# A change to a kernel

A Trainium2 kernel in Tile. Each change is traced through the code before it is run; then its result is given, and at the end why.

## The inputs

The reference program's inputs, by name, type and shape:

~~~text
x: float32 [2, 128, 64, 64]
L0_conv_ln1_w: float32 [128]
L0_conv_w_qkv: float32 [640, 128]
L0_conv_w_dw: float32 [640, 1, 3, 3]
L0_conv_temperature: float32 [4, 1, 1]
L0_conv_w_po: float32 [128, 128]
L0_conv_ln2_w: float32 [128]
L0_conv_w_proj: float32 [128, 128]
L0_conv_b_proj: float32 [128]
L1_conv_w2: float32 [128, 128, 1, 3]
L1_conv_p6w: float32 [1, 128, 7, 1]
L1_conv_w7: float32 [128, 1, 1, 5]
L1_conv_w8: float32 [128, 1, 5, 5]
L1_conv_p9w: float32 [1, 1, 7, 128]
L2_conv_kr_w: float32 [32, 32, 64, 33]
L2_conv_kr_x: float32 [32, 32, 64, 33]
L2_conv_kr_y: float32 [32, 32, 64, 33]
L2_conv_kr_z: float32 [32, 32, 64, 33]
L2_conv_ki_w: float32 [32, 32, 64, 33]
L2_conv_ki_x: float32 [32, 32, 64, 33]
L2_conv_ki_y: float32 [32, 32, 64, 33]
L2_conv_ki_z: float32 [32, 32, 64, 33]
L3_conv_wq: float32 [128, 128]
L3_conv_bq: float32 [128]
L3_conv_wk: float32 [128, 128]
L3_conv_bk: float32 [128]
L3_conv_wv: float32 [128, 128]
L3_conv_bv: float32 [128]
~~~

## The kernel

This version passes the check below. Parts that the changes do not touch are left out, as marked.

~~~python
import math
from contextlib import ExitStack, contextmanager
import numpy as np
import concourse.bass as bass
import concourse.tile as tile
from concourse import mybir
from concourse._compat import with_exitstack
F32 = mybir.dt.float32
AF = mybir.ActivationFunctionType
ALU = mybir.AluOpType
AX = mybir.AxisListType
PSUM = bass.MemoryType.PSUM
B, C, H, W = 2, 128, 64, 64
S = H * W
CH = 512
NCH = S // CH
ROWS = CH // W
NQT = S // 128
FW = W // 2 + 1
FH = H // 2 + 1
FROWS = 4
NF = FROWS * FW
def _blocks():
    f8 = np.float64
    k = {}
    k["ident"] = np.eye(128)
    k["group"] = np.kron(np.eye(32), np.full((4, 4), 0.25))
    k["center"] = np.eye(128) - 1.0 / 128
    k["mean"] = np.full((128, 128), 1.0 / 128)
    first = dict(k)
    k = {}
    ang = 2 * np.pi * np.outer(np.arange(H), np.arange(FH)) / H
# ... lines 33 to 41 stand in the diff
    inv = np.stack([np.concatenate([c, s], 1), np.concatenate([-s, c], 1)], 1).reshape(2 * FW, 2 * W)
    k["inv_w"] = inv
    k["inv_w_mirror"] = inv * np.repeat([1.0, -1.0], W)
    ang = 2 * np.pi * np.outer(np.arange(FH), np.arange(H)) / H
    k["inv_h"] = np.stack([np.cos(ang), -np.sin(ang)], 1).reshape(2 * FH, H) / (H * W)
    second = dict(k)
    k = {}
    sel = np.zeros((2, 128, 64))
# ... lines 50 to 54 left out
    k["upper"] = np.repeat([0.0, 1.0] * 4, 16).reshape(128, 1)
    k["sign"] = 1 - 2 * k["upper"]
    third = dict(k)
    return first, second, third
def _packed(blocks):
    where, at, parts = {}, 0, []
# ... lines 61 to 67 left out
_CONSTS = [_packed(b) for b in _blocks()]
def _load_consts(nc, pool, src, n):
    array, where = _CONSTS[n]
# ... lines 71 to 78 left out
    for n, _ in enumerate(main):
        if n % every == every - 1:
            next(side, None)
    for _ in side:
        pass
def _group_stats(nc, pool, psum_tile, x, cst, eps_t):
    st = pool.tile([128, NCH, 6], F32, tag="gn_st", name="gn_st")
# ... lines 86 to 135 left out
        pt = ps_pool.tile([128, 2, CH], F32, tag="sp", name="ps_maxt")
# ... lines 137 to 142 left out
def _attn_pass(nc, p_pool, ps_pool, acc_pool, blocks, q, k, values, hs, d, nh, done):
    waiting = []
    acc = [None]
    def multiply(qb, kt, p, w):
        if kt == 0 and p == 0:
            acc[0] = acc_pool.tile([128, CH], F32, tag="acc", name="ps_acc")
# ... lines 149 to 159 left out
    for qb in range(NCH):
        qm = blocks[qb % len(blocks)]
        _own_rows(nc, qm, q, slice(qb * CH, (qb + 1) * CH), hs, d + 1, nh)
        for kt in range(NQT):
            for p in range(0, nh, 2):
# ... lines 165 to 173 left out
                w = p_pool.tile([128, 2, CH], F32, tag="weights", name="weights")
                nc.scalar.activation(w, ps, AF.Exp)
                waiting.append((qb, kt, p, w))
                if len(waiting) > 1:
                    multiply(*waiting.pop(0))
                yield
    for x in waiting:
# ... lines 181 to 183 left out
def _layer0_general(ctx, tc, X, a, cst, eps5):
    nc = tc.nc
    HS, D, NH = 64, 32, 2
    one = ctx.enter_context(tc.tile_pool(name="l0_one", bufs=1))
    small = ctx.enter_context(tc.tile_pool(name="l0_small", bufs=2))
# ... lines 189 to 192 left out
    def acc():
        return accp.tile([128, CH], F32, tag="acc", name="ps_acc")
    ident = cst["ident"]
# ... lines 196 to 208 left out
    with tc.tile_pool(name="l0_w", bufs=2) as wp:
# ... lines 210 to 238 left out
        ps = acc()
# ... lines 240 to 258 left out
    for b in range(B):
        x = X[:, b, :]
        with tc.tile_pool(name="l0_xn", bufs=1) as xp, tc.tile_pool(name="l0_ch", bufs=5) as cp:
# ... lines 262 to 376 left out
        with tc.tile_pool(name="l0_p", bufs=3) as pp, tc.tile_pool(name="l0_fin", bufs=5) as cp:
            q_blocks = _zero_blocks(nc, cp, 2, NH, CH, "q_block")
            def attend(t):
                def values(kt, j):
                    return vt[:, kt, t, j : j + 2, :].rearrange("p a d -> p (a d)")
                def done(qb, ac):
# ... lines 383 to 389 left out
                    rows = slice(64 * t, 64 * t + 64)
# ... lines 391 to 403 left out
            for c in range(NCH):
# ... lines 405 to 412 left out
                pz = acc()
                nc.tensor.matmul(pz, w_pr, yn, start=True, stop=True)
                nc.vector.scalar_tensor_tensor(x[:, cols], pz, b_pr, x[:, cols], ALU.add, ALU.add)
def _skewed(first, second, n, depth=1):
    waiting = []
    for i in range(n + depth):
        if i < n:
            waiting.append((i, first(i)))
        if i >= depth:
            second(*waiting.pop(0))
ON_TILES = [(0, s) for s in (0, 1, 3, 4)] + [(1, s) for s in range(4)]
@with_exitstack
def _layer1(ctx, tc, X, a, cst, here=None, there=None):
    nc = tc.nc
    ctx.enter_context(_in_order(tc))
    one = ctx.enter_context(tc.tile_pool(name="l1_one", bufs=1))
    two = ctx.enter_context(tc.tile_pool(name="l1_two", bufs=2))
    psp = ctx.enter_context(tc.tile_pool(name="l1_ps", bufs=6, space=PSUM))
    pcp = ctx.enter_context(tc.tile_pool(name="l1_pc", bufs=2, space=PSUM))
    ident = cst["ident"]
    def bank():
        return psp.tile([128, CH], F32, tag="bank", name="ps_bank")
# ... lines 435 to 443 left out
    nc.sync.dma_start(p9.rearrange("p k c -> p (k c)"), a["L1_conv_p9w"].to_broadcast([128, 7 * C]))
    mhalf = one.tile([128, 1], F32, name="mhalf")
    nc.vector.memset(mhalf, -0.5)
    d7 = one.tile([128, C], F32, name="d7")
    dg = one.tile([128, 8, 32], F32, name="dg")
    def prepared():
        nc.vector.tensor_scalar_mul(p6, p6, -1.0 / (math.sqrt(S) * math.sqrt(7 * C)))
        nc.vector.tensor_scalar_mul(d7, ident, w7[:, 2:3])
        fold = one.tile([128, 32], F32, name="fold")
        nc.vector.tensor_reduce(fold, ident.rearrange("p (j i) -> p i j", j=4), AX.X, ALU.add)
        for t, (w, s) in enumerate(ON_TILES):
            nc.vector.tensor_scalar_mul(dg[:, t, :], fold, (w7, w8)[w][:, s : s + 1])
    GP, TW = W + 8, W + 4
# ... lines 457 to 464 stand in the diff
        g = two.tile([128, H + 8, GP], F32, name="g")
        nc.gpsimd.memset(g[:, 0:4, :], 0.0)
        nc.gpsimd.memset(g[:, H + 4 : H + 8, :], 0.0)
        nc.gpsimd.memset(g[:, 4 : H + 4, 0:4], 0.0)
        nc.gpsimd.memset(g[:, 4 : H + 4, W + 4 : W + 8], 0.0)
        for c in range(NCH):
            r = slice(c * ROWS, (c + 1) * ROWS)
            _normalized(
                nc,
                g[:, 4 + c * ROWS : 4 + (c + 1) * ROWS, 4 : W + 4],
                xi[:, r, :],
                st[:, 0:1],
                st[:, 1:2],
            )
        return g
# ... lines 480 to 540 left out
    def on_tiles(g, t2, n):
        ps = [bank() for _ in range(4)]
        for t, (w, s) in enumerate(ON_TILES):
            for c in range(4):
                h0 = n * H // 2 + c * ROWS
                for r in range(4):
                    rows, to = slice(32 * r, 32 * r + 32), slice(32 * c, 32 * c + 32)
# ... lines 548 to 566 left out
    def weights(t3, swapped):
        t9 = two.tile([128, 7, C], F32, name="t9")
        for k in range(7):
            got = t3[:, 6 - k, :] if k > 2 else swapped[:, k * C : (k + 1) * C]
# ... lines 571 to 575 left out
    def combined(t9, t2, c):
        ps = bank()
# ... lines 578 to 584 left out
            )
        return ps
    def added(b, lo, x):
        to = X[:, b, lo : lo + x.free_size()]
        nc.vector.tensor_add(to, x, to)
# ... lines 590 to 598 stand in the diff
    t9 = [weights(*x) for x in t3]
    rest = taps(1, g[1])
    steps = iter(())
    for b in range(B):
        for c in range(NCH):
            if c in (0, 2):
                z = on_tiles(g[b], t2[b], c // 2)
                some(rest, 4)
            ps = combined(t9[b], t2[b], c)
            some(rest, 2)
            some(steps, 1)
            added(b, c * CH, ps)
            if c in (1, 3):
                added(b, c // 2 * S // 2, z)
# ... lines 613 to 646 stand in the diff
        name="l2_aps", bufs=4, space=PSUM
    ) as aps:
        def stats(b, st):
            return _stats_steps(
                nc,
                ap,
                lambda: aps.tile([128, CH], F32, tag="pt", name="ps_stat"),
                X[:, b, :],
                cst,
                mhalf,
                st,
            )
        st = here
        if st is None:
            st = ap.tile([128, 2], F32, tag="st", name="st")
            for _ in stats(0, st):
                pass
        for b in range(B):
# ... lines 665 to 668 left out
            if b + 1 < B:
                st = ap.tile([128, 2], F32, tag="st", name="st")
                steps = stats(b + 1, st)
# ... lines 672 to 677 left out
                pt = aps.tile([128, CH], F32, tag="pt", name="ps_pt")
# ... lines 679 to 687 left out
            def transformed(i, gt):
                py = aps.tile([128, CH], F32, tag="py", name="ps_py")
                for n in range(2):
                    nc.tensor.matmul(
                        py[:, n * 4 * FH : (n + 1) * 4 * FH],
                        gt[:, n * 128 : (n + 1) * 128],
                        k["fwd_h"],
                        start=True,
                        stop=True,
                    )
                nc.vector.tensor_copy(
                    y[:, b, :, :, 4 * i : 4 * i + 4].rearrange("p f c w -> p w c f"),
                    py[:, : 8 * FH].rearrange("p (w c f) -> p w c f", w=4, c=2),
                )
            _skewed(columns, transformed, W // 4)
# ... lines 703 to 785 stand in the diff
                pt = bank()
# ... lines 787 to 793 stand in the diff
                pzt = two.tile([2 * FW, 4, 4, 32], F32, name="pzt", bufs=4)
                nc.scalar.copy(
                    pzt.rearrange("p g r o -> p r g o"),
                    pt[: 2 * FW, :].rearrange("p (r g o) -> p r g o", r=4, g=4),
                )
                got.append(pzt)
                yield
        def back(kb, direct, image):
            for b in range(B):
                pq = bank()
                for j in range(4):
                    m = 4 * kb + 1 + j
                    both = m != FH - 1
                    to = pq[:, j * 128 : (j + 1) * 128]
                    lhs = direct[b][:, j].rearrange("p r o -> p (r o)")
                    nc.tensor.matmul(to, lhs, k["inv_w"], start=True, stop=not both)
                    if both:
                        lhs = image[b][:, 3 - j].rearrange("p r o -> p (r o)")
                        nc.tensor.matmul(to, lhs, k["inv_w_mirror"], start=False, stop=True)
                m = 4 * kb + 1
                nc.vector.tensor_copy(
                    y[:, b, m : m + 4, :, :].rearrange("p m c w -> p (m c w)"), pq
                )
                yield
                if kb == BLOCKS2 - 1:
                    pq = bank()
                    lhs = image[b][:, 0].rearrange("p r o -> p (r o)")
                    nc.tensor.matmul(pq[:, :128], lhs, k["inv_w"], start=True, stop=True)
                    nc.vector.tensor_copy(
                        y[:, b, 0, :, :].rearrange("p c w -> p (c w)"), pq[:, :128]
                    )
                    yield
        def chain(*gens):
            for g in gens:
                yield from g
# ... lines 829 to 857 stand in the diff
    ) as cps:
        for b in range(B):
            xi = X[:, b, :].rearrange("p (h w) -> p h w", w=W)
            def turned_back(i):
                pt = cps.tile([128, CH], F32, tag="pt", name="ps_pt")
                for n in range(4):
                    nc.tensor.transpose(
                        pt[: 2 * FH, n * 128 : (n + 1) * 128],
                        y[:, b, :, :, 4 * i + n].rearrange("p f c -> p (f c)"),
                        ident,
                    )
                next(steps, None)
                zt = cp.tile([2 * FH, 4, 128], F32, name="zt")
                nc.scalar.copy(zt.rearrange("p i c -> p (i c)"), pt[: 2 * FH, :])
# ... lines 872 to 882 left out
            steps = iter(())
            if there is not None and b == 1:
                steps = _stats_steps(
                    nc,
                    cp,
                    lambda: cps.tile([128, CH], F32, tag="pt", name="ps_stat"),
# ... lines 889 to 895 left out
def _layer3_general(ctx, tc, X, a, cst, src, out, eps5):
# ... lines 897 to 899 left out
    one = ctx.enter_context(tc.tile_pool(name="l3_one", bufs=1))
    qkp = ctx.enter_context(tc.tile_pool(name="l3_qk", bufs=2))
    two = ctx.enter_context(tc.tile_pool(name="l3_two", bufs=2))
    pp = ctx.enter_context(tc.tile_pool(name="l3_p", bufs=3))
    spp = ctx.enter_context(tc.tile_pool(name="l3_sp", bufs=3, space=PSUM))
    accp = ctx.enter_context(tc.tile_pool(name="l3_acc", bufs=2, space=PSUM))
    ident = cst["ident"]
# ... lines 907 to 944 left out
    def all_values(g):
        vt = one.tile([128, NQT, 4, 3, 16], F32, tag="vt", name="vt")
        for kt in range(0, NQT, 4):
            ps = sp()
            for i in range(4):
                got = ps[:, i // 2, (i % 2) * 192 : (i % 2 + 1) * 192]
# ... lines 951 to 953 left out
            for i in range(4):
                got = ps[:, i // 2, (i % 2) * 192 : (i % 2 + 1) * 192]
                to = vt[:, kt + i].rearrange("p g a d -> p (g a d)")
                nc.vector.tensor_add(to, got, bv)
        return vt
    def attend(b, t, q, k, vt):
        rows = slice(64 * t, 64 * t + 64)
# ... lines 961 to 963 left out
        def done(qb, ac):
# ... lines 965 to 983 left out
    for _ in top(*qk[0]):
# ... lines 985 to 1006 left out
def _in_order(tc):
    block = tc.nc.cur_bb.bb.instructions
    start, last = len(block), {}
# ... lines 1010 to 1022 left out
def _attn_four(nc, p_pool, ps_pool, q, k, multiply):
    waiting = []
    for qb in range(NCH):
        for kt in range(NQT):
            ps = [ps_pool.tile([128, 2, CH], F32, tag="sp", name="ps_s") for _ in range(2)]
            for j in range(4):
                rows = slice(32 * j, 32 * j + 32)
# ... lines 1030 to 1036 left out
            w = p_pool.tile([128, 4, CH], F32, tag="weights", name="weights")
            for p in range(2):
                nc.scalar.activation(w[:, 2 * p : 2 * p + 2, :], ps[p], AF.Exp)
            waiting.append((qb, kt, w))
            if len(waiting) > 1:
                multiply(*waiting.pop(0))
            yield
    for x in waiting:
# ... lines 1045 to 1050 left out
        nc.gpsimd.memset(t[32 * j : 32 * j + 32, 32 * j : 32 * j + 32], 1.0)
    return t
def _power(nc, pool, out, x, least, add, exponent):
    nc.vector.tensor_scalar(out, x, least, add, ALU.max, ALU.add)
    nc.gpsimd.tensor_tensor(out, out, exponent.to_broadcast(list(out.shape)), ALU.pow)
def _stats_steps(nc, pool, psum_tile, x, cst, mhalf, got):
# ... lines 1057 to 1064 stand in the diff
    pm = psum_tile()
    nc.tensor.matmul(pm[:, 0:1], cst["group"], mv[:, 0:1], start=True, stop=True)
    mean = got[:, 0:1]
    nc.vector.tensor_copy(mean, pm[:, 0:1])
    d = pool.tile([128, 1], F32, tag="gn_d", name="gn_d")
    nc.vector.tensor_sub(d, mv[:, 0:1], mean)
    e = pool.tile([128, 1], F32, tag="gn_e", name="gn_e")
    nc.vector.scalar_tensor_tensor(e, d, d, mv[:, 1:2], ALU.mult, ALU.add)
    yield
    pv = psum_tile()
    nc.tensor.matmul(pv[:, 0:1], cst["group"], e, start=True, stop=True)
    _power(nc, pool, got[:, 1:2], pv[:, 0:1], 0.0, 1e-5, mhalf)
    yield
def _group_stats_pow(nc, pool, psum_tile, x, cst, mhalf):
    got = pool.tile([128, 2], F32, tag="gn_got", name="gn_got")
    for _ in _stats_steps(nc, pool, psum_tile, x, cst, mhalf, got):
# ... lines 1081 to 1087 stand in the diff
    cp = ctx.enter_context(tc.tile_pool(name="f0_ch", bufs=2))
    spp = ctx.enter_context(tc.tile_pool(name="f0_sp", bufs=3, space=PSUM))
    accp = ctx.enter_context(tc.tile_pool(name="f0_acc", bufs=1, space=PSUM))
    def sp():
        return spp.tile([128, 2, CH], F32, tag="sp", name="ps_sp")
    def acc(n):
        return accp.tile([128, CH], F32, tag=f"acc{n}", name=f"ps_acc{n}")
    ident = cst["ident"]
    mhalf = one.tile([128, 1], F32, name="mhalf")
    nc.vector.memset(mhalf, -0.5)
# ... lines 1098 to 1126 left out
    def spread(y):
        st = small.tile([128, 4, 6], F32, tag="ln_st", name="ln_st")
# ... lines 1129 to 1136 left out
    def scaled(y, r):
        out = cp.tile([128, 4, C], F32, tag="y", name="y")
        nc.vector.tensor_mul(out, y, r.unsqueeze(2).to_broadcast([128, 4, C]))
        return out
    def normalize(b):
# ... lines 1142 to 1146 left out
        turned, r, y = {}, {}, {}
        for c in range(NCH + 3):
# ... lines 1149 to 1153 left out
            if c < NCH:
# ... lines 1155 to 1163 left out
                turned[c] = cp.tile([128, 4, C], F32, tag="gt", name="gt", bufs=3)
# ... lines 1165 to 1173 left out
    def pointwise(pad, grp, half):
# ... lines 1175 to 1178 left out
        first, to = (0, 1) if half == 0 else (H // 2 - 1, 0)
        for r0 in range(0, H // 2 + 1, 2 * ROWS):
            n = min(2 * ROWS, H // 2 + 1 - r0)
            ps = sp() if n > 1 else acc(0).rearrange("p (o c) -> p o c", o=1)
            for i in range(0, n, ROWS):
                rows = min(ROWS, n - i)
# ... lines 1185 to 1196 left out
    def depthwise(grp, pad):
        ps = [sp() for _ in range(2)]
        for t in range(9):
            for c in range(4):
                for r in range(4):
                    rows, to = slice(32 * r, 32 * r + 32), slice(32 * c, 32 * c + 32)
# ... lines 1203 to 1211 left out
    def copy(out, in_):
        turn[0] += 1
        (nc.scalar.copy if turn[0] % 2 else nc.vector.tensor_copy)(out, in_)
# ... lines 1215 to 1224 left out
        for half in range(2):
# ... lines 1226 to 1247 left out
    def products(pool, qk, half, gram):
        tok = {}
        for r in range(5):
            if r < 4:
                ps = sp()
                for n in range(2):
                    for t in range(4):
                        nc.tensor.transpose(
                            ps[:, n, t * 128 : (t + 1) * 128],
                            qk[:, n, r, t * 128 : (t + 1) * 128],
                            ident,
                        )
                tok[r] = pool.tile([128, 2, CH], F32, tag="tok", name="tok", bufs=2)
                copy(tok[r], ps)
            if r >= 1:
                x = tok.pop(r - 1)
                for t in range(4):
                    nc.tensor.matmul(
                        gram[:, (r - 1) * 128 : r * 128],
                        x[:, 1, t * 128 : (t + 1) * 128],
                        x[:, 0, t * 128 : (t + 1) * 128],
                        start=(half == 0 and r == 1 and t == 0),
                        stop=(half == 1 and r == 4 and t == 3),
                    )
            yield
    def convolutions(pool, b, before):
        ss = small.tile([128, 2, 4], F32, tag="ss", name="ss")
        ss2 = small.tile([128, 2, 4, 2], F32, tag="ss2", name="ss2")
        gram = acc(1)
        order = [(1, 0), (1, 1), (0, 0), (0, 1), (3, 0), (4, 0), (3, 1), (4, 1)]
        frames = [frame(pool) for _ in range(2)]
        for n in range(2):
# ... lines 1280 to 1288 stand in the diff
            following = iter(())
            if n + 2 < len(order):
                frames.append(frame(pool))
                following = pointwise(frames[-1], *order[n + 2])
            if grp >= 3:
                if grp == 3:
                    qk = pool.tile([128, 2, 4, CH], F32, tag="qk2", name="qk2", bufs=1)
                for p in range(2):
                    copy(qk[:, grp - 3, 2 * p : 2 * p + 2, :], ps[p])
                run(following)
                for r in range(4):
                    squares(pool, qk[:, grp - 3, r, :], ss2[:, grp - 3, r, half : half + 1])
            else:
                out = (q1, k1)[grp]
                in_place(ps, half, out, 0)
                next(following, None)
                in_place(ps, half, out, 1)
                run(following)
                for i in range(2):
                    at = 2 * half + i
                    squares(
                        pool, out[:, at * 2 * CH : (at + 1) * 2 * CH], ss[:, grp, at : at + 1]
                    )
            if n == 0:
                for half in range(2):
                    run(pointwise(pads[half], 2, half))
                for _ in range(6):
# ... lines 1316 to 1324 stand in the diff
                run(value_tiles(0))
            elif n == 7:
                run(value_tiles(1))
                run(products(pool, qk, 1, gram))
            if n == 3:
                nq = inverse_norm(ss[:, 0, :], "nq1")
                nk = inverse_norm(ss[:, 1, :], "nk1")
                sc = small.tile([128, 1], F32, tag="sc", name="sc")
                nc.vector.scalar_tensor_tensor(sc, nq, nk, temp, ALU.mult, ALU.mult)
            if n == 4:
                for c in range(0, NCH, 2):
                    cols = slice(c * CH, (c + 2) * CH)
                    nc.vector.tensor_scalar_mul(q1[:, cols], q1[:, cols], sc)
            for _ in range((0, 0, 3, 3, 4, 4, 4, 0)[n]):
                next(taps, None)
        own = small.tile([128, 4, C], F32, tag="own", name="own", bufs=1)
# ... lines 1341 to 1349 left out
        ps = sp()
# ... lines 1351 to 1372 left out
        nc.vector.tensor_reduce(nm, lg, AX.X, ALU.max, negate=True)
# ... lines 1374 to 1384 left out
        pt = sp()
# ... lines 1386 to 1390 left out
        pt = sp()
# ... lines 1392 to 1394 left out
    def attention(pool, side):
        ac = [None, None]
        parts, pending, used = [None], [], {}
        def four(n, lhs, w, first, last):
            for j in range(4):
                rows = slice(32 * j, 32 * j + 32)
# ... lines 1401 to 1413 left out
        def multiply(qb, kt, w):
# ... lines 1415 to 1423 left out
            if i == 0:
                parts[0] = w
            else:
                t = parts[0]
                if i == 1:
                    parts[0] = pool.tile([128, 4, CH], F32, tag="sums", name="sums", bufs=2)
                nc.vector.tensor_add(
                    parts[0].rearrange("p j c -> p (j c)"),
                    t.rearrange("p j c -> p (j c)"),
                    w.rearrange("p j c -> p (j c)"),
                )
            if i == SUMMED - 1:
                pending.append((qb, kt // SUMMED, parts[0]))
        _weave(_attn_four(nc, pool, spp, q1, k1, multiply), side, 4)
# ... lines 1438 to 1443 stand in the diff
                pt = sp()[:, 0, :]
                for t in range(4):
                    nc.tensor.transpose(pt[:, t * 128 : (t + 1) * 128], y[c - 2][:, t, :], ident)
                yn[c - 2] = cp.tile([128, CH], F32, tag="gt", name="yn", bufs=3)
                nc.scalar.mul(yn[c - 2], pt, ln2)
            if c >= 3:
                pz = acc(0)
                nc.tensor.matmul(pz, w_pr, yn[c - 3], start=True, stop=True)
            if c < NCH:
                ps[c] = sp()[:, 0, :].rearrange("p (t c) -> p t c", t=4)
                for t in range(4):
# ... lines 1455 to 1468 stand in the diff
    def chain(*gens):
        for g in gens:
# ... lines 1471 to 1476 stand in the diff
        next(first)
        fold = one.tile([128, 4, 32], F32, name="fold")
        nc.vector.tensor_reduce(
            fold[:, 0, :], ident.rearrange("p (j i) -> p i j", j=4), AX.X, ALU.add
        )
        nc.vector.tensor_copy(fold[:, 1:, :], fold[:, 0:1, :].to_broadcast([128, 3, 32]))
        diag = one.tile([128, 5, 9, 32], F32, name="diag")
        wd = one.tile([128, 45], F32, name="wd")
        pw = acc(0)
        for g in range(5):
            nc.tensor.transpose(pw[:, g * 9 : g * 9 + 9], w_dw[:, g * C : (g + 1) * C], ident[:9, :9])
        nc.vector.tensor_copy(wd, pw[:, :45])
        nc.vector.tensor_mul(
            diag.rearrange("p g t i -> p (g t) i"),
            wd.unsqueeze(2).to_broadcast([128, 45, 32]),
            fold[:, 0:1, :].to_broadcast([128, 45, 32]),
        )
        nc.vector.tensor_scalar_mul(worst[:, 0:1], temp, -32.0)
        nc.vector.scalar_tensor_tensor(worst[:, 0:1], temp, 32.0, worst[:, 0:1], ALU.mult, ALU.max)
        run(first)
    before = iter(())
    for b in range(B):
        w2 = small.tile([128, 128], F32, tag="w2", name="w2")
        with tc.tile_pool(name="f0_conv", bufs=1) as pool, _in_order(tc):
            ss2, own = convolutions(pool, b, before)
        side = [channel_attention(ss2, own, w2)]
        if b + 1 < B:
            side.append(normalize(b + 1))
        with tc.tile_pool(name="f0_p", bufs=4) as pool:
            attention(pool, chain(*side))
# ... lines 1507 to 1512 stand in the diff
    SCALE = 1.0 / math.sqrt(C)
    OF_Q = [i % 16 for i in range(32)]
    OF_K = [16 + i % 16 for i in range(32)]
    ctx.enter_context(_in_order(tc))
    one = ctx.enter_context(tc.tile_pool(name="f3_one", bufs=1))
    two = ctx.enter_context(tc.tile_pool(name="f3_two", bufs=2))
    pp = ctx.enter_context(tc.tile_pool(name="f3_p", bufs=8))
    spp = ctx.enter_context(tc.tile_pool(name="f3_sp", bufs=3, space=PSUM))
    accp = ctx.enter_context(tc.tile_pool(name="f3_acc", bufs=2, space=PSUM))
    def acc():
        return accp.tile([128, CH], F32, tag="acc", name="ps_acc")
    k3 = _load_consts(nc, one, src, 2)
    upper, sign = k3["upper"], k3["sign"]
    lower = one.tile([128, 1], F32, name="lower")
    mhalf = one.tile([128, 1], F32, name="mhalf")
    nc.vector.memset(mhalf, -0.5)
# ... lines 1529 to 1546 left out
    def weights():
# ... lines 1548 to 1571 left out
        ps = acc()
# ... lines 1573 to 1580 left out
        ps = acc()
# ... lines 1582 to 1586 left out
    def queries_and_keys(b, t, f, q, k, idle):
        wqk, _, bqk, _ = f
        bq, bk, bk2 = (bqk[:, n, t : t + 1] for n in range(3))
        for c in range(NCH):
# ... lines 1591 to 1597 left out
            hi = two.tile([128, CH], F32R, tag="hi", name="hi", bufs=1)
# ... lines 1599 to 1611 left out
    def values(b, t, f, vt):
        _, wv, _, bv = f
# ... lines 1614 to 1645 left out
        ps = acc()
# ... lines 1647 to 1650 left out
    def attend(b, t, q, k, vt, early):
        ac = [None]
        def scores(qb, kt):
            ps = [spp.tile([128, 2, CH], F32, tag="sp", name="ps_s") for _ in range(2)]
            for n in range(2):
                for j in range(4):
                    rows = slice(32 * j, 32 * j + 32)
# ... lines 1658 to 1665 left out
            for p in range(2):
                w.append(pp.tile([128, 2, CH], F32, tag="weights", name="weights"))
# ... lines 1668 to 1683 left out
        def done(qb, ps):
            cols = slice(qb * CH, (qb + 1) * CH)
            places = [
# ... lines 1687 to 1702 left out
        waiting = []
        for qb in range(NCH):
            for kt in range(NQT):
                if kt % 3 == 0:
                    over = next(early, early) is early
                waiting.append((qb, kt, scores(qb, kt)))
                if len(waiting) > 2:
                    multiply(*waiting.pop(0))
                yield kt if over else None
        for x in waiting:
            multiply(*x)
    def work():
        for b in range(B):
            f = []
            yield from folded(b, f)
            for t in range(2):
                first = b == 0 and t == 0
# ... lines 1720 to 1736 left out
    side = work()
# ... lines 1738 to 1740 left out
    for _ in up_to_next(side):
        pass
    while found:
        b, t, got = found.pop()
        beside = up_to_next(side)
        for kt in attend(b, t, *got):
            if kt in (4, 12, 20):
                next(beside, None)
        for _ in beside:
            pass
def _input(nc, X, a, b):
    for i in range(4):
        cols = slice(i * (S // 4), (i + 1) * (S // 4))
        nc.sync.dma_start(X[:, b, cols], a["x"][b, :, cols])
def _inputs(tc, keep, a):
    nc = tc.nc
    X = keep.tile([128, B, S], F32, name="X")
    _input(nc, X, a, 0)
    cst = _load_consts(nc, keep, a["consts0"], 0)
    eps5 = keep.tile([128, 1], F32, name="eps5")
    nc.vector.memset(eps5, 1e-5)
# ... lines 1762 to 1788 stand in the diff
            pt = fp.tile([1, 128], F32, name="ps_most")
            nc.tensor.transpose(pt, most, cst["ident"])
            top = keep.tile([1, 1], F32, name="top")
            nc.vector.tensor_reduce(top, pt, AX.X, ALU.max)
            nc.vector.tensor_scalar(within, top, LIMIT, None, ALU.is_le)
# ... lines 1794 to 1796 left out
def _laid_out(inputs):
    get = {k: np.asarray(v) for k, v in inputs.items()}
    a = {"x": get["x"].reshape(B, C, S)}
    for k in ("ln1_w", "ln2_w", "b_proj"):
        a[f"L0_conv_{k}"] = get[f"L0_conv_{k}"]
    a["L0_conv_temperature"] = get["L0_conv_temperature"].reshape(4, 1, 1)
# ... lines 1803 to 1810 left out
    for part in "ri":
# ... lines 1812 to 1826 left out
    for i, (array, _) in enumerate(_CONSTS):
# ... lines 1828 to 1844 left out
~~~

## The check

Each version is built for the chip and then run in the instruction-level simulator with its race detector on. The run must end, and the outputs must be finite and agree with the reference within bounds. A version can fail by a data race, a semaphore race, a deadlock, NaN or inf, wrong values, a read of memory that it has not written, or a refusal by the build. The simulator fills memory that was never written with NaN and refuses most reads of bytes that still belong to an earlier tile. Tile gives a tile its slot at its first write; tiles of one tag take their slots in the order in which the code first writes them, while other ready work may be reordered; a deadlock over slots is found when the kernel is built.

## Change 1, to the kernel above

~~~diff
--- before.py
+++ after.py
@@ -33,9 +33,13 @@
     k["fwd_h"] = np.kron(np.eye(2), np.concatenate([np.cos(ang), -np.sin(ang)], 1))
     ang = 2 * np.pi * np.outer(np.arange(W), np.arange(FW)) / W
     c, s = np.cos(ang), np.sin(ang)
-    direct = np.concatenate([np.concatenate([s, c, -s], 1), np.concatenate([-c, s, c], 1)], 0)
-    image = np.concatenate([np.concatenate([s, c, -s], 1), np.concatenate([c, -s, -c], 1)], 0)
-    k["fwd_w_both"] = np.concatenate([direct, image], 1)
+    k["fwd_w_both"] = np.zeros((2, W, 2, FW + 1, 2))
+    for image, sign in enumerate((1, -1)):
+        k["fwd_w_both"][0, :, image, :FW, 0] = c
+        k["fwd_w_both"][0, :, image, :FW, 1] = -s
+        k["fwd_w_both"][1, :, image, :FW, 0] = sign * s
+        k["fwd_w_both"][1, :, image, :FW, 1] = sign * c
+    k["fwd_w_both"] = k["fwd_w_both"].reshape(2 * W, 4 * (FW + 1))
     alpha = np.full((FW, 1), 2.0)
     alpha[0] = alpha[-1] = 1.0
     c, s = alpha * c.T, alpha * s.T
@@ -457,8 +461,9 @@
     def padded(b):
         x = X[:, b, :]
         xi = x.rearrange("p (h w) -> p h w", w=W)
-        st = here
-        if b or st is None:
+        if here is not None:
+            st = here[:, b]
+        else:
             st = two.tile([128, 2], F32, tag="st", name="st")
             for _ in _stats_steps(nc, two, bank, x, cst, mhalf, st):
                 pass
@@ -590,9 +595,8 @@
     def some(gen, n):
         for _ in range(n):
             next(gen, None)
-    g = [padded(0)]
+    g = [padded(b) for b in range(B)]
     prepared()
-    g.append(padded(1))
     xt, t2 = zip(*(columns_and_convolved(x) for x in g))
     t3 = [correlated(x) for x in xt]
     some(taps(0, g[0]), 42)
@@ -613,34 +617,45 @@
         if there is not None and b == 0:
             steps = _stats_steps(nc, two, bank, X[:, 0, :], cst, mhalf, there)
 BLOCKS2 = H // 8
+PAIRS = (FW + 1) // 2
 SIGN2 = ((1, -1, -1, -1), (1, 1, 1, -1), (1, -1, 1, 1), (1, 1, -1, 1))
+def _weights_by_rows(nc, pool, a):
+    tiles = {}
+    for kb in range(BLOCKS2):
+        for mirror in (False, True):
+            lo = H - 4 - 4 * kb if mirror else 4 * kb + 1
+            for part in "ri":
+                name = f"w2_{part}{2 * kb + mirror}"
+                t = pool.tile([128, 32, NF], F32, tag=name, name=name)
+                for p in range(4):
+                    array = a[f"L2_conv_k{part}_{'wxyz'[p]}"]
+                    at, r0 = 0, lo
+                    if lo == FH - 1:
+                        nc.sync.dma_start(t[32 * p : 32 * p + 32, :, :FW], array[:, :, 0, :])
+                        at, r0 = FW, lo + 1
+                    nc.sync.dma_start(
+                        t[32 * p : 32 * p + 32, :, at:],
+                        array[:, :, r0 : lo + 4, :].rearrange("i o h w -> i o (h w)"),
+                    )
+                tiles[kb, mirror, part] = t
+    return tiles
 @with_exitstack
-def _layer2(ctx, tc, X, a, cst, src, here=None, there=None):
+def _layer2(ctx, tc, X, weights, cst, src, here=None, there=None):
     nc = tc.nc
     ctx.enter_context(_in_order(tc))
     one = ctx.enter_context(tc.tile_pool(name="l2_one", bufs=1))
     mhalf = one.tile([128, 1], F32, name="mhalf")
     nc.vector.memset(mhalf, -0.5)
-    wpool = ctx.enter_context(tc.tile_pool(name="l2_w", bufs=5))
+    wpool = ctx.enter_context(tc.tile_pool(name="l2_w", bufs=2))
     ident = cst["ident"]
     k = _load_consts(nc, one, src, 1)
-    names = "wxyz"
+    signs = one.tile([128, 1], F32, name="signs")
+    nc.vector.memset(signs, -1.0)
+    nc.vector.memset(signs[0:32, :], 1.0)
     def rows_of_weights(kb, mirror):
-        lo = H - 4 - 4 * kb if mirror else 4 * kb + 1
-        ws = []
-        for part in "ri":
-            wt = wpool.tile([128, 32, NF], F32, tag="w", name=f"w_{part}")
-            for p in range(4):
-                array = a[f"L2_conv_k{part}_{names[p]}"]
-                at, r0 = 0, lo
-                if lo == FH - 1:
-                    nc.sync.dma_start(wt[32 * p : 32 * p + 32, :, :FW], array[:, :, 0, :])
-                    at, r0 = FW, lo + 1
-                nc.sync.dma_start(
-                    wt[32 * p : 32 * p + 32, :, at:],
-                    array[:, :, r0 : lo + 4, :].rearrange("i o h w -> i o (h w)"),
-                )
-            ws.append(wt)
+        ws = wpool.tile([128, 2, 32, NF], F32, tag="w", name="w_ri")
+        for n, part in enumerate("ri"):
+            nc.sync.dma_start(ws[:, n], weights[kb, mirror, part])
         return ws
     y = one.tile([128, B, FH, 2, W], F32, name="y")
     with tc.tile_pool(name="l2_a", bufs=3) as ap, tc.tile_pool(
@@ -703,83 +718,120 @@
     two = ctx.enter_context(tc.tile_pool(name="l2_two", bufs=2))
     with tc.tile_pool(name="l2_e", bufs=3) as ep, tc.tile_pool(
         name="l2_ps", bufs=2, space=PSUM
-    ) as psp:
+    ) as psp, tc.tile_pool(name="l2_pz", bufs=1, space=PSUM) as pzp:
         def bank(tag="bank"):
             return psp.tile([128, CH], F32, tag=tag, name=f"ps_{tag}")
-        def spectra(kb, es, halves):
-            for s in halves:
-                es[s] = ep.tile([128, 4, 4, B, 3, FW], F32, tag="e", name="e")
-            todo = [4 * kb + 1 + j for j in range(4)] + [0] * (kb == BLOCKS2 - 1)
-            def transposed(m):
-                pt = bank()
-                for b in range(B):
-                    nc.tensor.transpose(
-                        pt[:, b * 128 : (b + 1) * 128],
-                        y[:, b, m, :, :].rearrange("p c w -> p (c w)"),
-                        ident,
+        def spectra(kb):
+            return [4 * kb + 1 + j for j in range(4)] + [0] * (kb == BLOCKS2 - 1)
+        def transposed(m):
+            pt = bank()
+            for b in range(B):
+                nc.tensor.transpose(
+                    pt[:, b * 128 : (b + 1) * 128],
+                    y[:, b, m, :, :].rearrange("p c w -> p (c w)"),
+                    ident,
+                )
+            yt = two.tile([128, B, 128], F32, name="yt", bufs=4)
+            nc.scalar.copy(yt.rearrange("p b i -> p (b i)"), pt[:, : B * 128])
+            return yt
+        def transformed(yt):
+            pe = bank("pe")
+            for b in range(B):
+                nc.tensor.matmul(
+                    pe[:, b * 8 * PAIRS : (b + 1) * 8 * PAIRS],
+                    yt[:, b, :],
+                    k["fwd_w_both"],
+                    start=True,
+                    stop=True,
+                )
+            return pe[:, : B * 8 * PAIRS].rearrange("p (b s f c) -> p b s f c", b=B, s=2, c=2)
+        def placed(kb, m, got, image, e, scalar):
+            if image:
+                if m == FH - 1:
+                    return
+                s, row = (1, 4 * kb + 4 - m) if m else (0, 0)
+            else:
+                if not m:
+                    return
+                s, row = 0, m - 4 * kb - 1
+            def copied(r, p, n=1):
+                to = slice(32 * p, 32 * p + 32 * n)
+                of = slice(32 * (r ^ p), 32 * (r ^ p) + 32 * n)
+                sign = signs if n == 4 else float(SIGN2[r][p])
+                out = e[to, row, :, 4 * r : 4 * r + 4].rearrange("p f (b c) -> p b f c", c=2)
+                sign = sign[to, :] if n == 4 else sign
+                if scalar:
+                    nc.scalar.mul(out, got[of, :, s], sign)
+                else:
+                    nc.vector.tensor_scalar_mul(out, got[of, :, s], sign)
+            copied(0, 0, 4)
+            copied(2, 2, 2)
+            copied(2, 0)
+            copied(2, 1)
+            yield
+            for r in (1, 3):
+                for p in range(4):
+                    copied(r, p)
+                yield
+        def together(*gens):
+            gens = list(gens)
+            while gens:
+                for g in list(gens):
+                    if next(g, gens) is gens:
+                        gens.remove(g)
+                yield
+        def rows_in(kb, rows, places, es, yts=None):
+            if yts is None:
+                yts = [transposed(m) for m in rows]
+                yield
+            gots = [transformed(yt) for yt in yts]
+            yield
+            yield from copies(kb, rows, gots, places, es)
+        def copies(kb, rows, gots, places, es):
+            for image in places:
+                if es[image] is None:
+                    es[image] = ep.tile([128, 4, 2 * PAIRS, 8 * B], F32, tag="e", name="e")
+                yield from together(
+                    *(
+                        placed(kb, m, got, image, es[image], i % 2 == 0)
+                        for i, (m, got) in enumerate(zip(rows, gots))
                     )
-                yt = two.tile([128, B, 128], F32, name="yt")
-                nc.scalar.copy(yt.rearrange("p b i -> p (b i)"), pt[:, : B * 128])
-                return yt
-            def transformed(m, yt):
-                places = []
-                if m and 0 in halves:
-                    places.append((0, es[0], m - 4 * kb - 1))
-                if 1 in halves and m != FH - 1:
-                    places.append((1, es[1], 4 * kb + 4 - m) if m else (0, es[1], 0))
-                if not places:
-                    return
-                pe = bank("pe")
-                for b in range(B):
+                )
+        def products(ws, e, pz):
+            z = two.tile([128, PAIRS, 2, 4, 16], F32, name="z", bufs=1)
+            zf = z.rearrange("p j n a x -> p (j n a x)")
+            for j in range(PAIRS):
+                last = j == PAIRS - 1
+                if j % 4 == 0:
+                    ph = bank() if last else pzp.tile([128, CH], F32, tag=f"z{j}", name="ps_z")
+                for s in range(4):
+                    fw = s * FW + 2 * j
+                    if last:
+                        w = ws[:, :, :, fw : fw + 1].to_broadcast([128, 2, 32, 2])
+                    else:
+                        w = ws[:, :, :, fw : fw + 2]
+                    out = ph[32 * s : 32 * s + 32, j % 4 * 128 : j % 4 * 128 + 128]
                     nc.tensor.matmul(
-                        pe[:, b * 6 * FW : (b + 1) * 6 * FW],
-                        yt[:, b, :],
-                        fwd_w,
+                        out.rearrange("p (n f o) -> p n f o", n=2, f=2),
+                        e[:, s, 2 * j : 2 * j + 2, :].rearrange("p f x -> p (f x)"),
+                        w.rearrange("p n o f -> p n f o"),
                         start=True,
                         stop=True,
                     )
-                got = pe[:, : B * 6 * FW].rearrange("p (b s e f) -> p b s e f", b=B, s=2, e=3)
-                for r in range(4):
-                    for p in range(4):
-                        to, of = slice(32 * p, 32 * p + 32), slice(32 * (r ^ p), 32 * (r ^ p) + 32)
-                        for s, e, row in places:
-                            out, x = e[to, row, r], got[of, :, s]
-                            if p % 2:
-                                nc.vector.tensor_scalar_mul(out, x, float(SIGN2[r][p]))
-                            else:
-                                nc.scalar.mul(out, x, float(SIGN2[r][p]))
-                    yield
-            waiting = []
-            for i in range(len(todo) + 1):
-                if i < len(todo):
-                    waiting.append((todo[i], transposed(todo[i])))
-                    yield
-                if i:
-                    yield from transformed(*waiting.pop(0))
-        half = FW // 2 + 1
-        def products(ws, e, got):
-            ph = [bank(f"freq{n}") for n in range(2)]
-            for fw in range(FW):
-                for n in range(2):
-                    for s in range(4):
-                        out = ph[fw // half][
-                            32 * s : 32 * s + 32, (fw % half) * 16 : (fw % half + 1) * 16
-                        ]
-                        nc.tensor.matmul(
-                            out.rearrange("p (x c) -> p x c", c=2),
-                            ws[n][:, :, s * FW + fw],
-                            e[:, s, :, :, 1 - n : 3 - n, fw].rearrange("p r b e -> p (r b) e"),
-                            start=(n == 0),
-                            stop=(n == 1),
-                        )
+                if j % 4 == 3 or last:
+                    lo, n = j // 4 * CH, (j % 4 + 1) * 128
+                    nc.vector.transpose(zf[:, lo : lo + n], ph[:, :n])
                 yield
-            pz = two.tile([128, 4 * B, FW, 2], F32, name="pz")
-            for n, (lo, hi) in enumerate(((0, half), (half, FW))):
-                (nc.vector.tensor_copy if n else nc.scalar.copy)(
-                    pz[:, :, lo:hi, :].rearrange("p x f c -> p f x c"),
-                    ph[n][:, : (hi - lo) * 16].rearrange("p (f x c) -> p f x c", x=4 * B, c=2),
-                )
-            got.append(pz)
+            for c in range(2):
+                parts = [
+                    z[:, :, n, 0::3, (c + n) % 2 :: 2]
+                    for n in range(2)
+                ]
+                nc.vector.tensor_tensor(
+                    pz[:, :, :, c].rearrange("p x (j f) -> p j f x", f=2),
+                    *parts,
+                    ALU.add if c else ALU.subtract,
+                )
             yield
         def turned(pz, got):
             for b in range(B):
@@ -787,7 +839,7 @@
                 for r in range(4):
                     nc.tensor.transpose(
                         pt[: 2 * FW, r * 128 : (r + 1) * 128],
-                        pz[:, r * B + b, :, :].rearrange("p f c -> p (f c)"),
+                        pz[:, r * B + b, :FW, :].rearrange("p f c -> p (f c)"),
                         ident,
                     )
                 yield
@@ -829,29 +881,52 @@
         def alongside(main, side, steps):
             done = 0
             for n, _ in enumerate(main):
-                while done < steps * (n + 1) / (FW + 1):
+                while done < steps * (n + 1) / PAIRS:
                     next(side, None)
                     done += 1
             for _ in side:
                 pass
-        fwd_w = k["fwd_w_both"]
+        pzs = [
+            two.tile([128, 4 * B, 2 * PAIRS, 2], F32, name=f"pz{n}", bufs=1) for n in range(2)
+        ]
         es = [None, None]
-        for _ in spectra(0, es, (0,)):
-            pass
+        first = spectra(0)
+        for i in (0, 2):
+            for _ in rows_in(0, first[i : i + 2], (0,), es):
+                pass
         before = None
         for kb in range(BLOCKS2):
-            direct, image, pz, after = [], [], [], []
+            direct, image = [], []
             e, es = es, [None, None]
-            side = spectra(0, e, (1,))
+            nxt = spectra(kb + 1) if kb + 1 < BLOCKS2 else []
+            gots = []
+            def begun():
+                yts = [transposed(m) for m in nxt[:2]]
+                yield
+                gots.extend(transformed(yt) for yt in yts)
+                yield
+                yield from copies(kb + 1, nxt[:2], gots, (1,), es)
+            def ended():
+                yts = [transposed(m) for m in nxt[2:]]
+                yield from copies(kb + 1, nxt[:2], gots, (0,), es)
+                yield from turned(pzs[0], direct)
+                yield from rows_in(kb + 1, nxt[2:4], (0, 1), es, yts[:2])
+                if nxt[4:]:
+                    yield from rows_in(kb + 1, nxt[4:], (0, 1), es, yts[2:])
             if before:
-                side = chain(turned(before[2][1], before[1]), back(kb - 1, before[0], before[1]))
-            alongside(products(rows_of_weights(kb, False), e[0], pz), side, 8 if before else 20)
-            side = turned(pz[0], direct)
-            if kb + 1 < BLOCKS2:
-                side = chain(side, spectra(kb + 1, es, (0, 1)))
-            alongside(products(rows_of_weights(kb, True), e[1], pz), side, 24)
-            before = (direct, image, pz)
-        for _ in chain(turned(before[2][1], before[1]), back(BLOCKS2 - 1, before[0], before[1])):
+                side, n = [turned(pzs[1], before[1]), back(kb - 1, *before)], 7
+            else:
+                side, n = [rows_in(0, first[i : i + 2], (1,), e) for i in (0, 2)], 10
+            if nxt:
+                side.append(begun())
+                n += 5
+            alongside(products(rows_of_weights(kb, False), e[0], pzs[0]), chain(*side), n)
+            side, n = turned(pzs[0], direct), 4
+            if nxt:
+                side, n = ended(), 14
+            alongside(products(rows_of_weights(kb, True), e[1], pzs[1]), side, n)
+            before = (direct, image)
+        for _ in chain(turned(pzs[1], before[1]), back(BLOCKS2 - 1, *before)):
             pass
     with tc.tile_pool(name="l2_c", bufs=3) as cp, tc.tile_pool(
         name="l2_cps", bufs=4, space=PSUM
@@ -1057,8 +1132,7 @@
     st = pool.tile([128, NCH, 6], F32, tag="gn_st", name="gn_st")
     for c in range(NCH):
         nc.vector.bn_stats(st[:, c, :], x[:, c * CH : (c + 1) * CH])
-        if c % 2:
-            yield
+        yield
     mv = pool.tile([128, 2], F32, tag="gn_mv", name="gn_mv")
     nc.vector.bn_aggr(mv, st)
     yield
@@ -1081,7 +1155,7 @@
         pass
     return got[:, 0:1], got[:, 1:2]
 @with_exitstack
-def _layer0(ctx, tc, X, a, cst, worst, there):
+def _layer0(ctx, tc, X, a, cst, worst, there, dram):
     nc = tc.nc
     one = ctx.enter_context(tc.tile_pool(name="f0_one", bufs=1))
     small = ctx.enter_context(tc.tile_pool(name="f0_small", bufs=2))
@@ -1280,9 +1354,6 @@
             run(pointwise(frames[n], *order[n]))
         pads = [frame(pool, "vpad") for _ in range(2)]
         taps = value_taps(pads)
-        later = iter(())
-        if b == 1:
-            later = _stats_steps(nc, small, lambda: acc(0), X[:, 0, :], cst, mhalf, there)
         qk = None
         for n, (grp, half) in enumerate(order):
             ps = depthwise(grp, frames.pop(0))
@@ -1316,9 +1387,6 @@
                     next(before, None)
             elif n == 1:
                 run(before)
-            if n in (3, 4):
-                for _ in range(4):
-                    next(later, None)
             if n == 5:
                 run(products(pool, qk, 0, gram))
             elif n == 6:
@@ -1438,6 +1506,12 @@
         sums()
     def finish(b, w2):
         x = X[:, b, :]
+        stats = []
+        if b == B - 1:
+            stats = [
+                _stats_steps(nc, small, lambda: acc(1), X[:, i, :], cst, mhalf, there[:, i])
+                for i in range(B)
+            ]
         ps, r, y, yn = {}, {}, {}, {}
         for c in range(NCH + 3):
             if 2 <= c < NCH + 2:
@@ -1455,14 +1529,19 @@
                     tok = slice(c * CH + t * 128, c * CH + (t + 1) * 128)
                     nc.tensor.matmul(ps[c][:, t, :], q1[:, tok], w_po, start=True, stop=False)
                     nc.tensor.matmul(ps[c][:, t, :], v[:, tok], w2, start=False, stop=True)
+            if 1 <= c < NCH + 1:
+                y[c - 1] = scaled(ps[c - 1], r[c - 1])
             if c < NCH:
                 r[c] = spread(ps[c])
-            if 1 <= c < NCH + 1:
-                y[c - 1] = scaled(ps[c - 1], r[c - 1])
             if c >= 3:
                 cols = slice((c - 3) * CH, (c - 2) * CH)
                 nc.vector.scalar_tensor_tensor(x[:, cols], pz, b_pr, x[:, cols], ALU.add, ALU.add)
+                for i in stats:
+                    next(i)
             yield
+        for _ in range(4):
+            for i in stats:
+                next(i, None)
     def run(gen):
         for _ in gen:
             pass
@@ -1471,6 +1550,7 @@
             yield from g
     for b in range(1, B):
         _input(nc, X, a, b)
+    rows_of_weights = _weights_by_rows(nc, dram, a)
     with _in_order(tc):
         first = normalize(0)
         next(first)
@@ -1507,6 +1587,7 @@
         before = finish(b, w2)
     with _in_order(tc):
         run(before)
+    return rows_of_weights
 @with_exitstack
 def _layer3(ctx, tc, X, a, cst, src, out, worst, here):
     nc = tc.nc
@@ -1762,27 +1843,29 @@
     return X, cst, eps5
 @with_exitstack
 def _general(ctx, tc, a, out):
+    dram = ctx.enter_context(tc.tile_pool(name="g_dram", bufs=1, space=bass.MemoryType.DRAM))
     keep = ctx.enter_context(tc.tile_pool(name="g_keep", bufs=1))
     X, cst, eps5 = _inputs(tc, keep, a)
     for b in range(1, B):
         _input(tc.nc, X, a, b)
     _layer0_general(tc, X, a, cst, eps5)
     _layer1(tc, X, a, cst)
-    _layer2(tc, X, a, cst, a["consts1"])
+    _layer2(tc, X, _weights_by_rows(tc.nc, dram, a), cst, a["consts1"])
     _layer3_general(tc, X, a, cst, a["consts2"], out, eps5)
 @with_exitstack
 def kernel_body(ctx, tc, a, out):
     nc = tc.nc
     flagp = ctx.enter_context(tc.tile_pool(name="flag", bufs=1))
     within = flagp.tile([1, 1], mybir.dt.int32, name="within")
+    dram = ctx.enter_context(tc.tile_pool(name="dram", bufs=1, space=bass.MemoryType.DRAM))
     with tc.tile_pool(name="keep", bufs=1) as keep:
         X, cst, eps5 = _inputs(tc, keep, a)
         worst = keep.tile([128, 1 + 2 * B], F32, name="worst")
-        st = keep.tile([128, 3, 2], F32, name="st")
-        _layer0(tc, X, a, cst, worst, st[:, 0])
-        _layer1(tc, X, a, cst, st[:, 0], st[:, 1])
-        _layer2(tc, X, a, cst, a["consts1"], st[:, 1], st[:, 2])
-        _layer3(tc, X, a, cst, a["consts2"], out, worst, st[:, 2])
+        st = keep.tile([128, B + 2, 2], F32, name="st")
+        rows_of_weights = _layer0(tc, X, a, cst, worst, st[:, :B], dram)
+        _layer1(tc, X, a, cst, st[:, :B], st[:, B])
+        _layer2(tc, X, rows_of_weights, cst, a["consts1"], st[:, B], st[:, B + 1])
+        _layer3(tc, X, a, cst, a["consts2"], out, worst, st[:, B + 1])
         with tc.tile_pool(name="flag_ps", bufs=1, space=PSUM) as fp:
             most = keep.tile([128, 1], F32, name="most")
             nc.vector.tensor_reduce(most, worst, AX.X, ALU.max)
~~~

### Trace

1. The diff, in order.
 - `fwd_w_both`: 128 x 198 becomes (2, W, 2, 34, 2), reshaped to 128 x 136.
 - `padded`: `here` becomes [128, B, 2] and is indexed `here[:, b]`. Both `g` tiles are made before `prepared()`.
 - `_weights_by_rows`: 32 DRAM tiles. `_layer2` takes them, with `l2_w` at 2 slots of [128, 2, 32, 132].
 - Spectra and products: `e` [128, 4, 34, 16], `z`, `pzs`, PSUM tags `z0`, `z4`, `z8`, `z12`. `turned` slices `:FW`, and the main loop is rewritten.
 - `_stats_steps`: a `yield` after every chunk instead of every second one.
 - `_layer0`: the statistics move from `convolutions` to `finish`, `scaled` moves ahead of `spread`, and the weight copies are started.
 - `_general`, `kernel_body`: DRAM pools; `st` is [128, B + 2, 2].

2. Constants. The old direct columns c, -s over s, c give re = c·yr + s·yi and im = -s·yr + c·yi. The new `[0,...,0] = c`, `[0,...,1] = -s`, `[1,...,0] = sign * s`, `[1,...,1] = sign * c` give the same for sign 1. For sign -1 they give c, -s over -s, -c, the old image entries. Columns run (s, f, c), matching `"p (b s f c) -> p b s f c"`. Column f = 33 is zero, so the pad is written. PSUM use is 2 * 136 = 272 of 512 columns. Closed.

3. Copies into `e`. For r = 0 the signs are 1, -1, -1, -1, and `signs` is memset to -1 and then to 1 on partitions 0 to 31. For r = 2, `copied(2, 2, 2)` writes 64..127 from 0..63: p = 2 reads block 0, p = 3 reads block 1, both with sign 1. Then p = 0 reads block 2 and p = 1 reads block 3. All match `r ^ p`. Does every row of the last image tile get written? At kb = 7, m = 29, 30, 31 give rows 3, 2, 1; m = 32 returns; m = 0 gives row 0. All four are written.

4. Products. Each matmul has lhsT [128, 32] as (f', x), with x = 4r + 2b + c, and a moving operand of 2·2·32 = 128 columns (n, f, o). Four of these fill one bank. The 32 x 32 transposes put o on the partitions and (j, n, f, f', x) on the free axis, which is z's [17, 2, 4, 16]. `0::3` picks f = f'. For c = 0, n = 0 takes real and n = 1 takes imaginary, under `ALU.subtract`: wr·er - wi·ei. For c = 1: wr·ei + wi·er. For j = 16 the weight column 32 is repeated and only the discarded f = 33 is affected. Each matmul has `start=True` and nothing accumulates, so clearing `has_written` bits, which the Trainium skill's PSUM page says touches bits and not data, does no harm. The arithmetic closes.

5. Slots. PSUM: `bank` 2, `pe` 2, and four `z` tags at 1 each, making 8 banks. Does `e` with 3 slots lock? kb = 0 holds e[0], e[1], then `begun` takes the third for es[1]. `ended` takes a fourth, after e[0]'s products have finished in the code. At kb = 1 the next `begun` takes e[1]'s slot from kb = 0, whose readers also came earlier. `pe`: two tiles live from `begun` into the first `copies` of `ended`, and the next two come after. `yt` has 4 slots for at most 3 new tiles. `pzt`: two direct and two image tiles for 4 slots. No cycle. SBUF shrinks: `l2_w` loses 16896 bytes and `e` 11904, against about 8704 for `z` and 2048 for `yt`.

6. DRAM weights. At `lo == FH - 1` (kb = 7, mirror, lo = 60 - 28 = 32), row 0 goes to `:FW` and rows 33..35 to the remaining 99 columns. Otherwise 4 rows fill 132. The reader `nc.sync.dma_start(ws[:, n], weights[kb, mirror, part])` names the same pool tile, so Tile orders it behind the writers.

7. Layer 0 statistics. How many `next` calls does a complete `_stats_steps` need now? The chunk loop yields 8 times (NCH = 4096/512 = 8), then once after `bn_aggr`, once after `e`, and once after `_power`. The final write `_power(nc, pool, got[:, 1:2], ...)` is therefore reached on call 11, and `got[:, 0:1]` is written on call 10. In `finish`, c runs 3 to 10, giving 8 calls, and `for _ in range(4)` gives 4 more: 12. At c = 3 chunk 0 is updated just before its `bn_stats`. Two interleaved generators use `gn_st` in `small`, with 2 slots. `st[:, 0]` and `st[:, 1]` are complete.

8. Layer 1, the other caller of the changed generator. `steps = _stats_steps(nc, two, bank, X[:, 0, :], cst, mhalf, there)` is set at the end of b = 0. The only advance is `some(steps, 1)` in the c loop, and that loop is printed whole, from `steps = iter(())` through `added(b, c // 2 * S // 2, z)`. During b = 0, `steps` is empty. During b = 1, c = 0 to 7 gives exactly 8 calls.
 Old count: 4 yields in the chunk loop plus 3 is 7, so 8 calls finished it. New count: call 1 does chunk 0, call 5 does chunk 4, call 8 does chunk 7 and stops at the loop's `yield`. `bn_aggr`, the mean copy and `_power` are never traced.
 Is there a drain afterwards? The diff shows `BLOCKS2 = H // 8` immediately after the assignment, so `_layer1` ends there.

9. Who else writes these bytes? `there` is `st[:, B]`, that is `st[:, 2]`, of the `keep` tile. Layer 0 gets `st[:, :B]`, so only indices 0 and 1. Layer 2 writes its own `there`, `st[:, B + 1]`. Nothing printed writes `st[:, 2]`.
 Who reads it? `_layer2` is called with `here = st[:, B]` and does `st = here`; `if st is None` is false, so `stats(0, st)` is skipped. The consuming lines 665 to 668 are left out, but `st` has no other purpose than normalizing batch 0. In the passing version `here` held finished statistics at this point.

10. Can those bytes hold something harmless? `keep` is opened at the start, after only the small `flag` pool in SBUF, and stays open through all layers, so no earlier tile has lent it finite data. Mean and scale for b = 0 are read from never-written bytes, which the simulator fills with NaN.

11. Layer 2's own later statistics (`next(steps, None)` in `turned_back`) run about 16 times if the loop covers W // 4 groups; the loop lines are left out. This comes after the fault in any case.

12. Weighing. The rewritten spectra and products, the slots and the DRAM copies close as far as printed. The certain fault, on every schedule, is the starved generator in `_layer1`: 8 calls against 11 needed, leaving `st[:, B]` unwritten when `_layer2` reads it. The forecast is a read of memory that was never written. NaN spreading from it would be the same fault seen one step later.

Verdict before the run: it reads memory that it has not written, or goes out of bounds (chance of passing: 4 in 100).

### Result

The version read memory that it had not written, or went out of bounds.

~~~text
RuntimeError: Attempt to read data for sbuf tensor st_74 (id: 11) accessed memory that's uninitialized
~~~

## Trying a fix

Step 8 found this fault: eight advances for eleven yields leave `there` unwritten. The message names only `st_74` (id 11), likely the `keep` tile `st`. Draining `steps` at `_layer1`'s end mends it; `_layer2`'s batch statistics, partly advanced in left-out lines, get the same drain.

~~~diff
--- before.py
+++ after.py
@@ -617,4 +617,6 @@
         if there is not None and b == 0:
             steps = _stats_steps(nc, two, bank, X[:, 0, :], cst, mhalf, there)
+    for _ in steps:
+        pass
 BLOCKS2 = H // 8
 PAIRS = (FW + 1) // 2
@@ -716,4 +718,6 @@
                 )
             _skewed(columns, transformed, W // 4)
+            for _ in steps:
+                pass
     two = ctx.enter_context(tc.tile_pool(name="l2_two", bufs=2))
     with tc.tile_pool(name="l2_e", bufs=3) as ep, tc.tile_pool(
~~~

The first drain traces `bn_aggr`, the mean copy and `_power`, so both columns of `st[:, B]` are written before `_layer2` reads them. It needs one PSUM bank at a time, after the convolution tiles are used. The second drain does nothing if the generator is already finished, and `steps` exists from b = 0. The main risk is a second fault in the rewritten spectra, products, slots or DRAM copies, which the first fault hid. Chance of passing: 80 in 100.

The patched version passed the check.

The printed calls and yields show that `_layer1`'s statistics were starved, and the pass agrees with that. Both drains went in together, so the pass alone does not tell them apart. The patched version was not run on a chip. The first drain cures this and keeps the change, but gives up weaving the remaining steps into the c loop of b = 1. The second drain is a guess: "partly advanced in left-out lines" is not shown, and no run tested that hunk alone. If those calls already suffice, it traces nothing.

## Why change 1 failed

The deciding rule is code: a Python generator issues only the instructions its calls reach. Before the change, the chunk loop made 4 yields and the rest 3, so the eight calls in `_layer1` covered all 7 and no drain was needed. By the code a chip would be harmed too, since layer 2 would normalize with whatever bytes lay there (not run).

The trace in hindsight. The forecast was right, by the real cause. Step 8 decided it, and steps 9 and 10 followed the bytes to `_layer2`. Step 7's count of 8 + 4 = 12 calls in `finish` also holds on a recount.

Step 8 is too narrow in calling `_layer1` the other caller: `_layer2` also starts the generator in `steps = stats(b + 1, st)`, where its advances are not printed, and no step counts them. The patched version drains that generator too, so its pass does not tell whether those calls alone would finish it.

Step 9 inferred the read from left-out lines; the message and the passing run agree with it. Step 11 rested on a left-out loop. The patched version keeps the rewritten spectra, products, slots and weight copies, so the closings of steps 2 to 6 meet no contradiction in the simulator.

To carry over. When a change adds yields to a generator that callers advance a fixed number of times, recount calls against yields at every printed call site, including those the diff leaves alone, and look for a drain.
